# A change to a kernel

A Trainium2 kernel in raw Bass. Each change is traced through the code before it is run; then its result is given, and at the end why.

## The inputs

The reference program's inputs, by name, type and shape:

~~~text
L0_attn_x: float32 [2, 2048, 256]
L0_attn_Wq: float32 [256, 256]
L0_attn_bq: float32 [256]
L0_attn_Wk: float32 [256, 256]
L0_attn_bk: float32 [256]
L0_attn_Wv: float32 [256, 256]
L0_attn_bv: float32 [256]
L0_attn_Wo: float32 [256, 256]
L0_attn_bo: float32 [256]
L0_ffn_w_g: float32 [256, 8]
L0_ffn_c_fc: float32 [8, 256, 1024]
L0_ffn_c_proj: float32 [8, 1024, 256]
L0_c: float32 [2, 256]
L0_wmod: float32 [256, 1536]
~~~

## The kernel

This version passes the check below. Parts that the changes do not touch are left out, as marked.

~~~python
from contextlib import ExitStack
import numpy as np
import concourse.bass as bass
from concourse import mybir
B, T, D = 2, 2048, 256
N = B * T
H, DH = 16, 16
BH = B * H
NE, HID = 8, 1024
P = 128
TT = N // P
KC = D // P
CAP = int(2 * 1.25 * N / NE)
CAP += CAP % 2
SLOTS = NE * CAP
BLK = 256
NB = CAP // BLK
assert NB * BLK == CAP
TRASH = SLOTS + BLK
XROWS = TRASH + 2 * N
EPS = 1e-5
QT = 8
UQ = QT * P
NKT = T // P
VW = 32
KS = 6 * DH
PRO = 65
ROUTER_AT = 33000
PU = 33
def adaln_block(nc, x, wqk, bqk, wv, bv, wo, bo, wg, cfc, cproj, c, wmod, trig, consts, out):
    f32, bf16, i32, f32r = mybir.dt.float32, mybir.dt.bfloat16, mybir.dt.int32, mybir.dt.float32r
    ALU, ACT, AX = mybir.AluOpType, mybir.ActivationFunctionType, mybir.AxisListType
    qs = nc.dram_tensor("q_parts", [BH, 3 * DH, T], bf16, kind="Internal").ap()
    ks = nc.dram_tensor("k_parts", [BH, 3 * DH, T], bf16, kind="Internal").ap()
    os_ = nc.dram_tensor("o_heads", [BH, DH + 1, T], f32, kind="Internal").ap()
    linv = nc.dram_tensor("inv_sums", [BH, T], f32, kind="Internal").ap()
    xe = nc.dram_tensor("x_slots", [XROWS, D], f32, kind="Internal").ap()
    ye = nc.dram_tensor("y_slots", [SLOTS, D], f32, kind="Internal").ap()
    ctx = ExitStack()
    with ctx:
        def sb(name, shape, dt=f32, stack=ctx):
            return stack.enter_context(nc.sbuf_tensor(name, shape, dt))
        def sem(name):
            return ctx.enter_context(nc.semaphore(name))
# ... lines 45 to 51 left out
        GA, GB, CB, SB = range(4)
# ... lines 53 to 63 left out
        att = ExitStack()
        vall = sb("vall", [P, BH, NKT, DH + 1], stack=att)
        stk = sb("stk", [P, 4, T], bf16, att)
        qmx, kmx = stk[0:KS, 0:2, :], stk[0:KS, 2:4, :]
        qex = sb("qex", [KS + 3, 2, T], bf16, att)
        kex = sb("kex", [KS + 3, 2, T], bf16, att)
        vst = sb("vst", [P, 2, NKT, VW], stack=att)
        pr = sb("pr", [P, 4, UQ], stack=att)
        osb = sb("osb", [P, 2, 256], stack=att)
        zero = osb[:].rearrange("p a n -> p (a n)")
        mxp = sb("mxp", [P, 2, QT, 4], stack=att)
        nm = sb("nm", [P, 2, QT], stack=att)
        nmr = sb("nmr", [P, 2, 2, QT], stack=att)
        nil = sb("nil", [P, QT], stack=att)
        nmp = sb("nmp", [P, 2, 3, QT], bf16, att)
        nms = sb("nms", [3 * QT, 2, P], bf16, att)
# ... lines 80 to 101 left out
        ls = sb("ls", [P, 256], stack=epi)
        cxT = sb("cxT", [P, KC, T], stack=epi)
# ... lines 104 to 129 left out
        ps = ctx.enter_context(nc.psum_tensor("ps", [P, 8, 512], f32))
        bank = [ps[:, b, :] for b in range(8)]
        names = """c_in w_in x_in0 x_in1 x_in2 x_in3 zero_set zero_out v_one
            sil_exp sil_rep modc_mm bc_mm mod_done dch pch ach std_in std_out xn_done xT_mm hT_done
            qk_mm qk_used v_mm v_used r_done hi_done mid_in mid_done lo_in lo_done parts_out0 parts_out1 idb
            mxld0 mxld1 exld0 exld1 item mxfree nm_done nmp_done shift0 shift1
            vst_done st_mm p_done pv_mm o_done oout0 oout1
            bo_mm bo_done l_in l_rec l_out lb_in cx_pool cx_dve wo_mm x1_done xn2_done h2_dve h2_pool
            h2T_mm h2T_done lg_mm lg_out
            ex_in ex_done oh_done cum_mm idx_done slots_in wt_in wt_hi wt_done xr_in0 xr_in1 tx_mm xT_hi xT_sb
            fc_mm hh_done ht_done hl_done pj_mm y_done y_out0 y_out1 g_in0 g_in1 g_in2 g_in3 comb out_done""".split()
        S = {n: sem(n) for n in names}
        block = ctx.enter_context(nc.Block())
        def turned(i, u):
            if isinstance(i, int) and 4 * i + u == 0:
                return 33
            quiet = isinstance(i, int) and 4 * i + u == 2 * BH - 1
            return v1(i, 4 * PU, PRO + PU * (u - 1) + (1 if quiet else 11))
        def v1(i, a, c_):
            return i * a + c_
        NBODY = BH // 2
        SPLIT = NBODY // B
        TB = TT // B
        @block.sync
        def _(sp):
# ... lines 155 to 170 left out
            ZN = TRASH // P * D // 512
# ... lines 172 to 183 left out
            for par in range(2):
                sp.wait_ge(S[f"parts_out{par}"], 4 * 12 * 16)
            def load_stacks(qd, kd, par, head, sm):
                for dst, scr, q in ((qd, qs, True), (kd, ks, False)):
                    sp.dma_start(dst[0:48, par, :], scr[head, :, :]).then_inc(sm, 16)
                    src = scr[head, 0:32, :] if q else scr[head, 16:48, :]
                    sp.dma_start(dst[48:80, par, :], src).then_inc(sm, 16)
                    src = scr[head, 0:16, :] if q else scr[head, 32:48, :]
                    sp.dma_start(dst[80:96, par, :], src).then_inc(sm, 16)
            def shift(par, half, count):
                sp.wait_ge(S["mxfree"], count)
                dst = qex[KS:KS + 3, par, UQ * half:UQ * half + UQ].rearrange("r (t q) -> r t q", t=QT)
                sp.dma_start(dst, nms[:, half, :]).then_inc(S[f"shift{half}"], 16)
            load_stacks(qmx, kmx, 0, 0, S["mxld0"])
            load_stacks(qmx, kmx, 1, 1, S["mxld1"])
            load_stacks(qex, kex, 0, 0, S["exld0"])
            shift(0, 0, turned(0, 0))
            def body(i, last):
                for n in range(2):
                    head = i * 2 + n
                    final = last and n == 1
                    if not last:
                        sp.wait_ge(S["item"], v1(i, 4 * PU, PRO + 2 * PU * n))
                        load_stacks(qmx, kmx, n, i * 2 + (n + 2), S[f"mxld{n}"])
                    if not final:
                        if n or not isinstance(i, int):
                            sp.wait_ge(S["st_mm"], v1(i, 64, 32 * n))
                        load_stacks(qex, kex, 1 - n, i * 2 + (n + 1), S[f"exld{1 - n}"])
                    shift(n, 1, turned(i, 2 * n + 1))
                    for half in range(2):
                        if half == 1 and not final:
                            pass
                        sp.wait_ge(S["o_done"], v1(i, 4, 2 * n + half + 1))
                        for g in range(4):
                            q0 = UQ * half + 256 * g
                            sp.dma_start(os_[head, :, q0:q0 + 256],
                                         osb[32 * g:32 * g + DH + 1, half, :]).then_inc(S[f"oout{half}"], 16)
                        if half == 0 and not final:
                            shift(1 - n, 0, turned(i, 2 * n + 2))
            with sp.Fori(0, NBODY - 1) as i:
                body(i, False)
            body(NBODY - 1, True)
            sp.wait_ge(S["slots_in"], 2 * TT * 16)
            def load_rows_at(par, blk):
                sp.dma_start(xr[:, par], xe.rearrange("(g t p) d -> g p t d", p=P, t=2)[blk]) \
                    .then_inc(S[f"xr_in{par}"], 16)
            load_rows_at(0, 0)
            load_rows_at(1, 1)
            def moe_body(i, last):
                for e in range(2):
                    for b in range(NB):
                        n = e * NB + b
                        if not (last and n >= 2 * NB - 1):
                            sp.wait_ge(S["tx_mm"], v1(i, 2 * NB, n + 1))
                            load_rows_at(n % 2, i * (2 * NB) + (n + 2))
                        sp.wait_ge(S["y_done"], v1(i, 4 * NB, 2 * n + 2))
                        sp.dma_start(ye.rearrange("(g t p) d -> g p t d", p=P, t=2)[i * (2 * NB) + n],
                                     yb[:, n % 2]).then_inc(S[f"y_out{n % 2}"], 16)
# ... lines 242 to 251 left out
        def _(dve):
            V = nc.vector
            chain = [0]
            def link(ins):
                chain[0] += 1
                ins.then_inc(S["dch"], 1)
                dve.wait_ge(S["dch"], chain[0])
# ... lines 259 to 288 left out
            V.tensor_copy(rep[:, :, 0, :], bv_s[:].unsqueeze(2).broadcast_to([P, KC, P])).then_inc(S["bo_done"], 1)
            dve.wait_ge(S["bo_mm"], 1)
            link(V.tensor_tensor(bob[:], bank[5][:, 0:D], bob[:], ALU.add))
            def norm_std(k, n0, n1):
                V.tensor_scalar(std[:, n0:n1], mv[:, n0:n1, 1], EPS, None, ALU.add).then_inc(S["std_in"], 1)
                dve.wait_ge(S["std_out"], k)
                link(V.reciprocal(rstd[:, n0:n1], std[:, n0:n1]))
# ... lines 296 to 301 left out
            def normed(g):
                if g >= 2:
                    dve.wait_ge(S["xT_mm"], 2 * (g - 1))
                for t in range(4):
                    n = 4 * g + t
                    V.tensor_scalar(xn[:, g % 2, t, :], xs[:, n, :], mv[:, n, 0:1], rstd[:, n:n + 1],
                                    ALU.subtract, ALU.mult).then_inc(S["xn_done"], 1)
            normed(0)
            dve.wait_ge(S["w_in"], 128)
            for g in range(8):
# ... lines 312 to 318 left out
                for s in range(2):
# ... lines 320 to 327 left out
                    link(V.tensor_tensor(rq[:, g % 2, 2 * s + 1], tq[:, 2], tq[:, 3], ALU.add))
                    V.engine_nop().then_inc(S["r_done"], 1) if False else None
                V.memset(stats[:, 0, 0:1], 0.0).then_inc(S["r_done"], 1)
            def reduce_item(i, c_, q, kq, par, first_of_unit, units_before):
                dve.wait_ge(S["item"], v1(i, 4 * PU, c_ + 1))
                if first_of_unit and (units_before is not None):
                    dve.wait_ge(S["nm_done"], units_before)
                V.reduce_max(mxp[:, par, q, kq:kq + 1], bank[4 + c_ % 2], AX.X).then_inc(S["mxfree"], 1)
            def unit_max(i, c_, par, count):
                dve.wait_ge(S["mxfree"], v1(i, 4 * PU, c_ + 1))
                V.tensor_reduce(nm[:, par, :], mxp[:, par], AX.X, ALU.max, negate=True).then_inc(S["nm_done"], 1)
            for k in range(32):
                reduce_item(0, k, k // 4, k % 4, 0, False, None)
            unit_max(0, 31, 0, 0)
            dve.wait_ge(S["item"], 33)
            V.tensor_copy(nms[:, 0, :], bank[4].bitcast(bf16)[0:3 * QT, 0:P]).then_inc(S["mxfree"], 1)
            for k in range(32):
                reduce_item(0, 33 + k, k // 4, k % 4, 1, False, None)
            unit_max(0, 64, 1, 0)
            def att_body(i, last):
                for u in range(4):
                    base = PRO + PU * u
                    quiet = last and u >= 2
                    for k in range(32):
                        if k == 10 and not (last and u == 3):
                            c_ = base + (0 if quiet else 10)
                            dve.wait_ge(S["item"], v1(i, 4 * PU, c_ + 1))
                            par = (u + 1) % 2
                            src = bank[4 + c_ % 2].bitcast(bf16)[0:3 * QT, 0:P]
                            heads = (u + 1) // 2
                            dve.wait_ge(S[f"shift{par}"], v1(i, 32, 16 * heads)) \
                                if (heads or not isinstance(i, int)) else None
                            V.tensor_copy(nms[:, par, :], src).then_inc(S["mxfree"], 1)
                        if not quiet:
                            c_ = base + k + (k >= 10)
                            if k == 0:
                                dve.wait_ge(S["nm_done"], v1(i, 4, u + 1))
                            reduce_item(i, c_, k // 4, k % 4, u % 2, False, None)
                        if u == 1 and k == 16 and isinstance(i, int) and i == SPLIT:
                            inv_sums(0)
                    if not quiet:
                        dve.wait_ge(S["nmp_done"], v1(i, 4, u + 1))
                        unit_max(i, base + 32, u % 2, 0)
            def inv_sums(b):
                dve.wait_ge(S["l_in"], 16 * (b + 1))
                V.reciprocal(ls[:], ls[:]).then_inc(S["l_rec"], 1)
            def batch_end(b):
                for t in range(TB * b, TB * b + TB):
                    dve.wait_ge(S["wo_mm"], t + 1)
                    y = t2[:, t % 2]
                    link(V.tensor_tensor(y[:, 0, :], bank[4 + t % 2][:, 0:D], bob[:], ALU.add))
                    link(V.tensor_tensor(y[:, 1, :], y[:, 0, :], bc[:, GA, b], ALU.mult))
                    V.tensor_tensor(xs[:, t, :], xs[:, t, :], y[:, 1, :], ALU.add).then_inc(S["x1_done"], 1)
                    dve.wait_ge(S["x1_done"], t + 1)
                    link(V.bn_stats(stats[:, t, :], xs[:, t, :]))
                    link(V.bn_aggr(mv[:, t, :], stats[:, t, :]))
                norm_std(2 + b, TB * b, TB * b + TB)
                for t in range(TB * b, TB * b + TB):
                    y = t2[:, t % 2]
                    if t % 2 and t > 1:
                        dve.wait_ge(S["h2_pool"], t // 2)
                    V.tensor_scalar(y[:, 0, :], xs[:, t, :], mv[:, t, 0:1], rstd[:, t:t + 1],
                                    ALU.subtract, ALU.mult).then_inc(S["xn2_done"], 1)
                    if t % 2 == 0:
                        dve.wait_ge(S["xn2_done"], t + 1)
                        link(V.tensor_tensor(y[:, 1, :], y[:, 0, :], bc[:, CB, b], ALU.mult))
                        V.tensor_tensor(h2[:, t, :], y[:, 1, :], bc[:, SB, b], ALU.add).then_inc(S["h2_dve"], 1)
                dve.wait_ge(S["lg_mm"], TB * b + TB)
                V.tensor_copy(lg[:, TB * b:TB * b + TB, :],
                              bank[6][:, 0:TB * NE].rearrange("p (t e) -> p t e", e=NE)).then_inc(S["lg_out"], 1)
# ... lines 398 to 406 left out
            V.tensor_tensor(cxT[:, 0, :], cxT[:, 0, :], lT[:, 0, :], ALU.mult).then_inc(S["cx_dve"], 1)
# ... lines 408 to 412 left out
            def over_e(a):
                return a.unsqueeze(2).broadcast_to([P, TT, NE])
            def over_t(a):
                return a.unsqueeze(1).broadcast_to([P, TT, NE])
            def pick(k, src):
                link(V.tensor_reduce(m12[:, k, :], src, AX.X, ALU.max))
                link(V.tensor_tensor(lw2[:], src, over_e(m12[:, k, :]), ALU.is_equal))
                link(V.tensor_tensor(lw2[:], lw2[:], over_t(iota_m8), ALU.mult))
                link(V.tensor_reduce(rk[:, 0, k, :], lw2[:], AX.X, ALU.min))
                link(V.tensor_tensor(oh[:, k], over_t(iota_m8), over_e(rk[:, 0, k, :]), ALU.is_equal))
# ... lines 423 to 464 left out
            def low_parts(i, n):
                for hf in range(2):
                    dve.wait_ge(S["ht_done"], v1(i, 4 * NB, 2 * n + hf + 1))
                    V.tensor_tensor(hdp[1][:, n % 2, 4 * hf:4 * hf + 4, :], hd[:, hf],
                                    hdp[0][:, n % 2, 4 * hf:4 * hf + 4, :].bitcast(f32), ALU.subtract) \
                        .then_inc(S["hl_done"], 1)
            def xt_out(i, n):
                dve.wait_ge(S["tx_mm"], v1(i, 2 * NB, n + 1))
                if not (isinstance(i, int) and i * 2 * NB + n < 2):
                    dve.wait_ge(S["fc_mm"], v1(i, 4 * NB, 2 * (n - 1)))
                src = bank[6 + n % 2].rearrange("p (k s) -> p k s", k=KC)
                V.tensor_copy(xTp[0][:, n % 2], src).then_inc(S["xT_hi"], 1)
                dve.wait_ge(S["xT_hi"], v1(i, 2 * NB, n + 1))
                V.tensor_tensor(xTp[1][:, n % 2], src, xTp[0][:, n % 2].bitcast(f32), ALU.subtract) \
                    .then_inc(S["xT_sb"], 1)
            def y_out(i, n):
                for t in range(2):
                    dve.wait_ge(S["pj_mm"], v1(i, 4 * NB, 2 * n + t + 1))
                    if t == 0 and not (isinstance(i, int) and i * 2 * NB + n < 2):
                        dve.wait_ge(S[f"y_out{n % 2}"], v1(i, 16 * NB, 16 * (n // 2)))
                    V.tensor_copy(yb[:, n % 2, t, :], bank[4 + t][:, 0:D]).then_inc(S["y_done"], 1)
            xt_out(0, 0)
            def moe_body(i, last):
                for n in range(2 * NB):
                    low_parts(i, n)
                    if not (last and n == 2 * NB - 1):
                        xt_out(i, n + 1)
                    y_out(i, n)
# ... lines 493 to 505 left out
        def _(act):
            A = nc.scalar
# ... lines 508 to 511 left out
            for g in range(8 + 1):
                if g < 8:
                    b = g // 4
                    for k in range(KC):
                        act.wait_ge(S["xT_mm"], 2 * g + k + 1)
                        if g >= 2:
                            act.wait_ge(S["v_mm"], g - 1)
                        if g == 0:
                            act.wait_ge(S["mod_done"], 1)
                        A.activation(hT[:, g % 2, k, :], bank[k], ACT.Identity, scale=modc[:, 1, k, b:b + 1],
                                     bias=modc[:, 0, k, b:b + 1]).then_inc(S["hT_done"], 1)
                if g >= 1:
                    m = g - 1
                    act.wait_ge(S["v_mm"], m + 1)
                    b, k0 = m // 4, m % 4 * 4
                    if m == 0:
                        act.wait_ge(S["v_one"], 4)
                    for j in range(2):
                        src = bank[6 + j].rearrange("p (t h d) -> p t h d", t=2, h=H)
                        for t in range(2):
                            A.activation(vall[:, b * H:(b + 1) * H, k0 + 2 * j + t, 0:DH], src[:, t],
                                         ACT.Copy).then_inc(S["v_used"], 1)
                    act.wait_ge(S["r_done"], m + 1)
                    if m >= 2:
                        act.wait_ge(S[f"parts_out{m % 2}"], 12 * 16 * (m // 2))
                    if m == 0:
                        act.wait_ge(S["bc_mm"], 4)
                    A.activation(parts[:, m % 2, 0], rq[:, m % 2], ACT.Copy).then_inc(S["hi_done"], 1)
                    act.wait_ge(S["mid_in"], m + 1)
                    A.activation(parts[:, m % 2, 1], rq[:, m % 2], ACT.Copy).then_inc(S["mid_done"], 1)
                    act.wait_ge(S["lo_in"], m + 1)
                    A.activation(parts[:, m % 2, 2], rq[:, m % 2], ACT.Copy).then_inc(S["lo_done"], 1)
            def exp_step(i, c_):
                act.wait_ge(S["st_mm"], v1(i, 64, c_ + 1))
                if not (isinstance(i, int) and i == 0 and c_ < 4):
                    act.wait_ge(S["pv_mm"], v1(i, 64, c_ - 3))
                s = c_ % 2
                A.activation(pr[:, c_ % 4, :], ps[:, 2 * s:2 * s + 2, :].rearrange("p a n -> p (a n)"), ACT.Exp,
                             scale=0.25).then_inc(S["p_done"], 1)
            def att_body(i, last, split=False):
                for u in range(4):
                    for k in range(NKT):
                        if not ((last or split) and u == 3 and k >= NKT - 2):
                            exp_step(i, NKT * u + k + 2)
                    act.wait_ge(S["pv_mm"], v1(i, 64, NKT * (u + 1)))
                    if not (isinstance(i, int) and i == 0 and u < 2):
                        act.wait_ge(S[f"oout{u % 2}"], v1(i, 128, 64 * (u // 2)))
                    A.activation(osb[:, u % 2, :], bank[6 + u % 2][:, 0:256], ACT.Copy).then_inc(S["o_done"], 1)
            def batch_end(b):
                n0 = TB * b
                act.wait_ge(S["std_in"], 2 + b)
                A.activation(std[:, n0:n0 + TB], std[:, n0:n0 + TB], ACT.Sqrt).then_inc(S["std_out"], 1)
                for t in range(n0, n0 + TB):
                    act.wait_ge(S["h2T_mm"], t + 1)
                    if t >= 2:
                        act.wait_ge(S["lg_mm"], t - 1)
                    A.activation(h2T[:, t % 2], bank[4 + t % 2][:, 0:D].rearrange("p (k n) -> p k n", k=KC),
                                 ACT.Copy).then_inc(S["h2T_done"], 1)
            act.wait_ge(S["zero_out"], 16 * (TRASH // P * D // 512))
            exp_step(0, 0)
            exp_step(0, 1)
# ... lines 573 to 582 left out
            batch_end(1)
            act.wait_ge(S["ex_in"], 1)
            A.activation(lw[:], lw2[:], ACT.Exp).then_inc(S["ex_done"], 1)
            def gelu(i, n):
                for hf in range(2):
                    act.wait_ge(S["fc_mm"], v1(i, 4 * NB, 2 * n + hf + 1))
                    if hf == 0 and not (isinstance(i, int) and i * 2 * NB + n < 2):
                        act.wait_ge(S["pj_mm"], v1(i, 4 * NB, 2 * (n - 1)))
                    src = ps[:, 2 * hf:2 * hf + 2, :].rearrange("p a n -> p (a n)")
                    A.activation(hdp[0][:, n % 2, 4 * hf:4 * hf + 4, :].rearrange("p m s -> p (m s)"), src,
                                 ACT.Gelu).then_inc(S["hh_done"], 1)
                    if not (isinstance(i, int) and i * 2 * NB + n < 1):
                        act.wait_ge(S["hl_done"], v1(i, 4 * NB, 2 * (n - 1) + hf + 1))
                    act.wait_ge(S["hh_done"], v1(i, 4 * NB, 2 * n + hf + 1))
                    A.activation(hd[:, hf].rearrange("p m s -> p (m s)"), src, ACT.Gelu).then_inc(S["ht_done"], 1)
# ... lines 598 to 603 left out
        def _(pool):
            G = nc.gpsimd
            for g in range(8):
# ... lines 607 to 609 left out
                G.tensor_tensor(rq[:, g % 2], rq[:, g % 2], parts[:, g % 2, 1], ALU.subtract).then_inc(S["lo_in"], 1)
            def split_max(i, count, par):
                if not (isinstance(i, int) and i == 0 and count <= 2):
                    pool.wait_ge(S["mxfree"], turned(i, count - 3))
                pool.wait_ge(S["nm_done"], v1(i, 4, count))
                chn = lambda ins, k: (ins.then_inc(S["pch"], 1), pool.wait_ge(S["pch"], v1(i, 16, 4 * (count - 1) + k)))
                chn(G.tensor_tensor(nmp[:, par, 0], nm[:, par], nil[:], ALU.add), 1)
                chn(G.tensor_tensor(nmr[:, par, 0], nm[:, par], nmp[:, par, 0], ALU.subtract), 2)
                chn(G.tensor_tensor(nmp[:, par, 1], nmr[:, par, 0], nil[:], ALU.add), 3)
                chn(G.tensor_tensor(nmr[:, par, 1], nmr[:, par, 0], nmp[:, par, 1], ALU.subtract), 4)
                G.tensor_tensor(nmp[:, par, 2], nmr[:, par, 1], nil[:], ALU.add).then_inc(S["nmp_done"], 1)
            def stage_values(i, n, head):
                G.tensor_copy(vst[:, n, :, 0:DH + 1], vall[:, head]).then_inc(S["vst_done"], 1)
            pool.wait_ge(S["v_used"], 32)
            pool.wait_ge(S["v_one"], 4)
            stage_values(0, 0, 0)
            split_max(0, 1, 0)
            split_max(0, 2, 1)
            def att_body(i, last):
                for n in range(2):
                    if not (last and n == 1):
                        if not (isinstance(i, int) and i == 0 and n == 0):
                            pool.wait_ge(S["pv_mm"], v1(i, 64, 32 * n))
                        stage_values(i, 1 - n, i * 2 + (n + 1))
                    for half in range(2):
                        if not last or n == 0:
                            split_max(i, 2 * n + half + 3, half)
                        if isinstance(i, int) and i == SPLIT:
                            if n == 0 and half == 0:
                                load_sums(0)
                            elif n == 0:
                                load_outputs(0)
                            else:
                                normalise(0, n - 1 + half, range(4))
            def load_sums(b):
                for half in range(2):
                    pool.wait_ge(S[f"oout{half}"], (b + 1) * H * 4 * 16)
                pool.dma_start(ls[:], os_[b * H:(b + 1) * H, DH, :]).then_inc(S["l_in"], 16)
            def load_outputs(b):
                pool.wait_ge(S["l_rec"], b + 1)
                pool.dma_start(linv[b * H:(b + 1) * H, :], ls[:]).then_inc(S["l_out"], 16)
                pool.wait_ge(S["l_out"], 16 * (b + 1))
                if b:
                    pool.wait_ge(S["wo_mm"], TB * b)
                for k in range(KC):
                    h0 = b * H + 8 * k
                    pool.dma_start(cxT[:, k, :], os_[h0:h0 + 8, 0:DH, :]).then_inc(S["lb_in"], 16)
                    pool.dma_start(lT[:, k, :], linv[h0:h0 + 8, :].unsqueeze(1).broadcast_to([8, DH, T])) \
                        .then_inc(S["lb_in"], 16)
            def normalise(b, k, quarters):
                pool.wait_ge(S["lb_in"], 2 * 16 * KC * (b + 1))
                for q in quarters:
                    part = slice(512 * q, 512 * q + 512)
                    G.tensor_tensor(cxT[:, k, part], cxT[:, k, part], lT[:, k, part], ALU.mult) \
                        .then_inc(S["cx_pool"], 1)
            def batch_end(b):
                for t in range(TB * b + 1, TB * b + TB, 2):
                    pool.wait_ge(S["xn2_done"], t + 1)
                    y = t2[:, 1]
                    G.tensor_tensor(y[:, 1, :], y[:, 0, :], bc[:, CB, b], ALU.mult).then_inc(S["ach"], 1)
                    pool.wait_ge(S["ach"], t // 2 + 1)
                    G.tensor_tensor(h2[:, t, :], y[:, 1, :], bc[:, SB, b], ALU.add).then_inc(S["h2_pool"], 1)
            w1v = cfc.rearrange("e (k p) n -> e p k n", p=P)
            w2v = cproj.rearrange("e (k p) n -> e p k n", p=P)
            def load_weights(e):
                if e:
                    pool.wait_ge(S["wt_done"], 2 * e)
                pool.dma_start(stg[:, 0, :].rearrange("p (k n) -> p k n", k=KC), w1v[e]).then_inc(S["wt_in"], 16)
                pool.dma_start(stg[:, 1, :].rearrange("p (k n) -> p k n", n=D), w2v[e]).then_inc(S["wt_in"], 16)
            def split_weights(e):
                pool.wait_ge(S["wt_in"], 32 * (e + 1))
                if e >= 2:
                    pool.wait_ge(S["pj_mm"], 2 * NB * (e - 1))
                for j, w in enumerate((w1p, w2p)):
                    hi, lo = (w[c_][:, e % 2].rearrange("p k n -> p (k n)") for c_ in range(2))
                    G.tensor_copy(hi, stg[:, j, :]).then_inc(S["wt_hi"], 1)
                    pool.wait_ge(S["wt_hi"], 2 * e + j + 1)
                    G.tensor_tensor(lo, stg[:, j, :], hi.bitcast(f32), ALU.subtract).then_inc(S["wt_done"], 1)
            att_body(0, False)
            with pool.Fori(1, SPLIT) as i:
                att_body(i, False)
            att_body(SPLIT, False)
            batch_end(0)
            with pool.Fori(SPLIT + 1, NBODY - 1) as i:
                att_body(i, False)
            att_body(NBODY - 1, True)
            load_sums(1)
            load_outputs(1)
            normalise(1, 1, range(2, 4))
            pool.wait_ge(S["o_done"], 2 * BH)
            pool.wait_ge(S["lb_in"], 2 * 16 * KC * B)
            load_weights(0)
            batch_end(1)
# ... lines 703 to 714 left out
            for par in range(2):
                pool.wait_ge(S[f"y_out{par}"], NE * NB // 2 * 16)
            for t in range(TT):
                if t >= 4:
# ... lines 719 to 724 left out
        def _(pe):
            M = nc.tensor.matmul
# ... lines 727 to 735 left out
            for j, src in ((GA, 2), (GB, 5), (CB, 4), (SB, 3)):
# ... lines 737 to 740 left out
                m.then_inc(S["bc_mm"], 1)
            pe.wait_ge(S["bo_done"], 1)
            for k in range(KC):
                m = M(bank[5][:, 0:D], rep[:, k, 0, :], wo_s[:, k, :], start=(k == 0), stop=(k == KC - 1))
            m.then_inc(S["bo_mm"], 1)
            pe.wait_ge(S["mod_done"], 1)
            pe.wait_ge(S["w_in"], 128)
# ... lines 748 to 767 left out
                    for k in range(KC):
                        m = M(bank[6 + t // 2][:, D * (t % 2):D * (t % 2) + D], hT[:, g % 2, k, P * t:P * t + P],
                              wv_s[:, k, :], start=(k == 0), stop=(k == KC - 1))
                m.then_inc(S["v_mm"], 1)
            def score(i, par, item, q, kq, free):
                if free:
                    pe.wait_ge(S["mxfree"], v1(i, 4 * PU, item - 1))
                M(bank[4 + item % 2], qmx[:, par, P * q:P * q + P], kmx[:, par, 512 * kq:512 * kq + 512],
                  start=True, stop=True).then_inc(S["item"], 1)
            def turn(i, item, par, count):
                pe.wait_ge(S["nmp_done"], v1(i, 4, count))
                pe.wait_ge(S["mxfree"], v1(i, 4 * PU, item - 1))
                nc.tensor.transpose(bank[4 + item % 2].bitcast(bf16)[0:3 * QT, 0:P],
                                    nmp[:, par].rearrange("p c t -> p (c t)"), identb[:]).then_inc(S["item"], 1)
            def scoresT(i, c_):
                n, half, k = c_ // 32 % 2, c_ // NKT % 2, c_ % NKT
                if not (isinstance(i, int) and i == 0 and c_ < 2):
                    pe.wait_ge(S["p_done"], v1(i, 64, c_ - 1))
                s = c_ % 2
                for j in range(2):
                    q0 = UQ * half + 512 * j
                    m = M(bank[2 * s + j], kex[:, n, P * k:P * k + P], qex[:, n, q0:q0 + 512], start=True, stop=True)
                m.then_inc(S["st_mm"], 1)
            def unit_ready(i, c_):
                n, half = c_ // 32 % 2, c_ // NKT % 2
                if half == 0:
                    pe.wait_ge(S[f"exld{n}"], v1(i, 96, 96 * (c_ // 64 + 1)))
                pe.wait_ge(S[f"shift{half}"], v1(i, 32, 16 * (c_ // 32 + 1)))
            def weigh(i, c_):
                n, unit, k = c_ // 32 % 2, c_ // NKT % 2, c_ % NKT
                pe.wait_ge(S["p_done"], v1(i, 64, c_ + 1))
                if k == 0 and not (isinstance(i, int) and i == 0 and c_ < 32):
                    pe.wait_ge(S["o_done"], v1(i, 4, c_ // NKT - 1))
                if k == 0 and unit == 0:
                    pe.wait_ge(S["vst_done"], v1(i, 2, n + 1))
                for g in range(4):
                    m = M(bank[6 + unit][32 * g:32 * g + VW, 0:256], vst[:, n, k, :],
                          pr[:, c_ % 4, 256 * g:256 * g + 256], start=(k == 0), stop=(k == NKT - 1),
                          tile_position=(0, 32 * g))
                m.then_inc(S["pv_mm"], 1)
            pe.wait_ge(S["mxld0"], 96)
            pe.wait_ge(S["idb"], 1)
            pe.wait_ge(S["r_done"], 8)
            for k in range(32):
                score(0, 0, k, k // 4, k % 4, k >= 2)
            turn(0, 32, 0, 1)
            for k in range(32):
                score(0, 0, 33 + k, QT + k // 4, k % 4, True)
            unit_ready(0, 0)
            pe.wait_ge(S["v_one"], 4)
            pe.wait_ge(S["v_used"], 32)
            scoresT(0, 0)
            def att_body(i, last):
                for u in range(4):
                    n, half = u // 2, u % 2
                    quiet = last and u >= 2
                    base = PRO + PU * u
                    for k in range(NKT):
                        c_ = NKT * u + k
                        if not (last and c_ == 63):
                            if k == NKT - 1:
                                unit_ready(i, c_ + 1)
                            scoresT(i, c_ + 1)
                        if not quiet:
                            if k == 0 and half == 0:
                                pe.wait_ge(S[f"mxld{1 - n}"], v1(i, 96, 96 * (n + 1)))
                            m = 2 * k
                            score(i, 1 - n, base + m + (m >= 10), QT * half + m // 4, m % 4, True)
                        weigh(i, c_)
                        if not quiet:
                            m = 2 * k + 1
                            score(i, 1 - n, base + m + (m >= 10), QT * half + m // 4, m % 4, True)
                        if k == 4 and not (last and u == 3):
                            turn(i, base + (0 if quiet else 10), (u + 1) % 2, u + 2)
            def logits(t):
                pe.wait_ge(S["h2T_done"], t + 1)
                for k in range(KC):
                    m = M(bank[6][:, NE * (t % TB):NE * (t % TB) + NE], h2T[:, t % 2, k, :], wg_s[:, k, :],
                          start=(k == 0), stop=(k == KC - 1))
                m.then_inc(S["lg_mm"], 1)
            def batch_end(b):
                n0 = TB * b
                items = PRO + PU * 4 * (SPLIT + 1) if b == 0 else PRO + PU * (2 * BH - 2) + 1
                pe.wait_ge(S["mxfree"], items)
                pe.wait_ge(S["o_done"], 4 * SPLIT + 3 if b == 0 else 2 * BH - 1)
                pe.wait_ge(S["cx_pool"], 8 + 2 * b)
                if b:
                    pe.wait_ge(S["cx_dve"], 2)
                for t in range(n0, n0 + TB):
                    if t >= n0 + 2:
                        pe.wait_ge(S["x1_done"], t - 1)
                    for k in range(KC):
                        m = M(bank[4 + t % 2][:, 0:D], cxT[:, k, P * (t - n0):P * (t - n0) + P], wo_s[:, k, :],
                              start=(k == 0), stop=(k == KC - 1))
                    m.then_inc(S["wo_mm"], 1)
                for t in range(n0, n0 + TB):
                    pe.wait_ge(S["h2_pool" if t % 2 else "h2_dve"], t // 2 + 1)
                    pe.wait_ge(*((S["h2T_done"], t - 1) if t >= n0 + 2 else (S["x1_done"], n0 + TB)))
                    for k in range(KC):
                        m = nc.tensor.transpose(bank[4 + t % 2][:, P * k:P * k + P], h2[:, t, P * k:P * k + P],
                                                ident)
                    m.then_inc(S["h2T_mm"], 1)
                    if t > n0:
                        logits(t - 1)
                logits(n0 + TB - 1)
                pe.wait_ge(S["lg_out"], b + 1)
# ... lines 874 to 883 left out
            ohf = oh[:].rearrange("p k t e -> p (k t e)")
            M(bank[5], tri, ohf, start=True, stop=True).then_inc(S["cum_mm"], 1)
            M(bank[6], onesm[:], ohf, start=True, stop=True).then_inc(S["cum_mm"], 1)
            def turn_rows(i, n):
                pe.wait_ge(S[f"xr_in{n % 2}"], v1(i, 16 * NB, 16 * (n // 2 + 1)))
                if not (isinstance(i, int) and i * 2 * NB + n < 2):
                    pe.wait_ge(S["xT_sb"], v1(i, 2 * NB, n - 1))
                for k in range(KC):
                    for t in range(2):
                        m = nc.tensor.transpose(bank[6 + n % 2][:, BLK * k + P * t:BLK * k + P * t + P],
                                                xr[:, n % 2, t, P * k:P * k + P], ident)
                m.then_inc(S["tx_mm"], 1)
            pe.wait_ge(S["idx_done"], 1)
            turn_rows(0, 0)
            PAIRS = ((0, 0), (0, 1), (1, 0))
# ... lines 899 to 935 left out
_ORDER = ["x", "wqk", "bqk", "wv", "bv", "wo", "bo", "wg", "cfc", "cproj", "c", "wmod", "trig", "consts"]
def kernel(L0_attn_x, L0_attn_Wq, L0_attn_bq, L0_attn_Wk, L0_attn_bk, L0_attn_Wv, L0_attn_bv, L0_attn_Wo,
# ... lines 938 to 945 left out
    ang = np.tile((np.arange(T, dtype=np.float32)[:, None] * inv[None]).T, (H, 1))
# ... lines 947 to 963 left out
    args = [nc.dram_tensor(k, arrays[k].shape, mybir.dt.from_np(arrays[k].dtype), kind="ExternalInput").ap()
            for k in _ORDER]
    out = nc.dram_tensor("out", (B, T, D), mybir.dt.float32, kind="ExternalOutput").ap()
# ... lines 967 to 970 left out
~~~

## The check

Each version is built for the chip and then run in the instruction-level simulator with its race detector on. The run must end, and the outputs must be finite and agree with the reference within bounds. A version can fail by a data race, a semaphore race, a deadlock, NaN or inf, wrong values, a read of memory that it has not written, or a refusal by the build. The simulator fills memory that was never written with NaN and refuses most reads of bytes that still belong to an earlier tile.

## Change 1, to the kernel above

~~~diff
--- before.py
+++ after.py
@@ -32,7 +32,7 @@
     ALU, ACT, AX = mybir.AluOpType, mybir.ActivationFunctionType, mybir.AxisListType
     qs = nc.dram_tensor("q_parts", [BH, 3 * DH, T], bf16, kind="Internal").ap()
     ks = nc.dram_tensor("k_parts", [BH, 3 * DH, T], bf16, kind="Internal").ap()
-    os_ = nc.dram_tensor("o_heads", [BH, DH + 1, T], f32, kind="Internal").ap()
+    os_ = nc.dram_tensor("o_heads", [2, BH, DH + 1, T], f32, kind="Internal").ap()
     linv = nc.dram_tensor("inv_sums", [BH, T], f32, kind="Internal").ap()
     xe = nc.dram_tensor("x_slots", [XROWS, D], f32, kind="Internal").ap()
     ye = nc.dram_tensor("y_slots", [SLOTS, D], f32, kind="Internal").ap()
@@ -69,8 +69,8 @@
         kex = sb("kex", [KS + 3, 2, T], bf16, att)
         vst = sb("vst", [P, 2, NKT, VW], stack=att)
         pr = sb("pr", [P, 4, UQ], stack=att)
-        osb = sb("osb", [P, 2, 256], stack=att)
-        zero = osb[:].rearrange("p a n -> p (a n)")
+        osb = sb("osb", [P, 512], stack=att)
+        zero = osb[:]
         mxp = sb("mxp", [P, 2, QT, 4], stack=att)
         nm = sb("nm", [P, 2, QT], stack=att)
         nmr = sb("nmr", [P, 2, 2, QT], stack=att)
@@ -134,7 +134,7 @@
             qk_mm qk_used v_mm v_used r_done hi_done mid_in mid_done lo_in lo_done parts_out0 parts_out1 idb
             mxld0 mxld1 exld0 exld1 item mxfree nm_done nmp_done shift0 shift1
             vst_done st_mm p_done pv_mm o_done oout0 oout1
-            bo_mm bo_done l_in l_rec l_out lb_in cx_pool cx_dve wo_mm x1_done xn2_done h2_dve h2_pool
+            bo_mm bo_done l_in l_rec l_out lb_in cx_in cx_pool cx_dve wo_mm x1_done xn2_done h2_dve h2_pool
             h2T_mm h2T_done lg_mm lg_out
             ex_in ex_done oh_done cum_mm idx_done slots_in wt_in wt_hi wt_done xr_in0 xr_in1 tx_mm xT_hi xT_sb
             fc_mm hh_done ht_done hl_done pj_mm y_done y_out0 y_out1 g_in0 g_in1 g_in2 g_in3 comb out_done""".split()
@@ -211,13 +211,11 @@
                         load_stacks(qex, kex, 1 - n, i * 2 + (n + 1), S[f"exld{1 - n}"])
                     shift(n, 1, turned(i, 2 * n + 1))
                     for half in range(2):
-                        if half == 1 and not final:
-                            pass
                         sp.wait_ge(S["o_done"], v1(i, 4, 2 * n + half + 1))
                         for g in range(4):
-                            q0 = UQ * half + 256 * g
-                            sp.dma_start(os_[head, :, q0:q0 + 256],
-                                         osb[32 * g:32 * g + DH + 1, half, :]).then_inc(S[f"oout{half}"], 16)
+                            q0 = UQ * half + 512 * (g % 2)
+                            sp.dma_start(os_[g // 2, head, :, q0:q0 + 512],
+                                         osb[32 * g:32 * g + DH + 1, :]).then_inc(S[f"oout{half}"], 16)
                         if half == 0 and not final:
                             shift(1 - n, 0, turned(i, 2 * n + 2))
             with sp.Fori(0, NBODY - 1) as i:
@@ -332,7 +330,7 @@
                 dve.wait_ge(S["item"], v1(i, 4 * PU, c_ + 1))
                 if first_of_unit and (units_before is not None):
                     dve.wait_ge(S["nm_done"], units_before)
-                V.reduce_max(mxp[:, par, q, kq:kq + 1], bank[4 + c_ % 2], AX.X).then_inc(S["mxfree"], 1)
+                V.reduce_max(mxp[:, par, q, kq:kq + 1], bank[4 + c_ % 3], AX.X).then_inc(S["mxfree"], 1)
             def unit_max(i, c_, par, count):
                 dve.wait_ge(S["mxfree"], v1(i, 4 * PU, c_ + 1))
                 V.tensor_reduce(nm[:, par, :], mxp[:, par], AX.X, ALU.max, negate=True).then_inc(S["nm_done"], 1)
@@ -340,20 +338,23 @@
                 reduce_item(0, k, k // 4, k % 4, 0, False, None)
             unit_max(0, 31, 0, 0)
             dve.wait_ge(S["item"], 33)
-            V.tensor_copy(nms[:, 0, :], bank[4].bitcast(bf16)[0:3 * QT, 0:P]).then_inc(S["mxfree"], 1)
+            V.tensor_copy(nms[:, 0, :], bank[4 + 32 % 3].bitcast(bf16)[0:3 * QT, 0:P]).then_inc(S["mxfree"], 1)
             for k in range(32):
                 reduce_item(0, 33 + k, k // 4, k % 4, 1, False, None)
-            unit_max(0, 64, 1, 0)
             def att_body(i, last):
                 for u in range(4):
                     base = PRO + PU * u
                     quiet = last and u >= 2
                     for k in range(32):
+                        if k == 3 and not (last and u == 3):
+                            if not (isinstance(i, int) and i == 0 and u == 0):
+                                dve.wait_ge(S["nmp_done"], v1(i, 4, u))
+                            unit_max(i, base - 1, (u + 1) % 2, 0)
                         if k == 10 and not (last and u == 3):
                             c_ = base + (0 if quiet else 10)
                             dve.wait_ge(S["item"], v1(i, 4 * PU, c_ + 1))
                             par = (u + 1) % 2
-                            src = bank[4 + c_ % 2].bitcast(bf16)[0:3 * QT, 0:P]
+                            src = bank[4 + c_ % 3].bitcast(bf16)[0:3 * QT, 0:P]
                             heads = (u + 1) // 2
                             dve.wait_ge(S[f"shift{par}"], v1(i, 32, 16 * heads)) \
                                 if (heads or not isinstance(i, int)) else None
@@ -365,11 +366,8 @@
                             reduce_item(i, c_, k // 4, k % 4, u % 2, False, None)
                         if u == 1 and k == 16 and isinstance(i, int) and i == SPLIT:
                             inv_sums(0)
-                    if not quiet:
-                        dve.wait_ge(S["nmp_done"], v1(i, 4, u + 1))
-                        unit_max(i, base + 32, u % 2, 0)
             def inv_sums(b):
-                dve.wait_ge(S["l_in"], 16 * (b + 1))
+                dve.wait_ge(S["l_in"], 32 * (b + 1))
                 V.reciprocal(ls[:], ls[:]).then_inc(S["l_rec"], 1)
             def batch_end(b):
                 for t in range(TB * b, TB * b + TB):
@@ -544,7 +542,7 @@
             def exp_step(i, c_):
                 act.wait_ge(S["st_mm"], v1(i, 64, c_ + 1))
                 if not (isinstance(i, int) and i == 0 and c_ < 4):
-                    act.wait_ge(S["pv_mm"], v1(i, 64, c_ - 3))
+                    act.wait_ge(S["pv_mm"], v1(i, 32, c_ // 2 - 1))
                 s = c_ % 2
                 A.activation(pr[:, c_ % 4, :], ps[:, 2 * s:2 * s + 2, :].rearrange("p a n -> p (a n)"), ACT.Exp,
                              scale=0.25).then_inc(S["p_done"], 1)
@@ -553,10 +551,10 @@
                     for k in range(NKT):
                         if not ((last or split) and u == 3 and k >= NKT - 2):
                             exp_step(i, NKT * u + k + 2)
-                    act.wait_ge(S["pv_mm"], v1(i, 64, NKT * (u + 1)))
-                    if not (isinstance(i, int) and i == 0 and u < 2):
-                        act.wait_ge(S[f"oout{u % 2}"], v1(i, 128, 64 * (u // 2)))
-                    A.activation(osb[:, u % 2, :], bank[6 + u % 2][:, 0:256], ACT.Copy).then_inc(S["o_done"], 1)
+                    act.wait_ge(S["pv_mm"], v1(i, 32, NKT // 2 * (u + 1)))
+                    if not (isinstance(i, int) and i == 0 and u == 0):
+                        act.wait_ge(S[f"oout{(u + 1) % 2}"], v1(i, 128, 64 * ((u + 1) // 2)))
+                    A.activation(osb[:], bank[7], ACT.Copy).then_inc(S["o_done"], 1)
             def batch_end(b):
                 n0 = TB * b
                 act.wait_ge(S["std_in"], 2 + b)
@@ -629,10 +627,10 @@
                 for n in range(2):
                     if not (last and n == 1):
                         if not (isinstance(i, int) and i == 0 and n == 0):
-                            pool.wait_ge(S["pv_mm"], v1(i, 64, 32 * n))
+                            pool.wait_ge(S["pv_mm"], v1(i, 32, 16 * n))
                         stage_values(i, 1 - n, i * 2 + (n + 1))
                     for half in range(2):
-                        if not last or n == 0:
+                        if (not last or n == 0) and not (isinstance(i, int) and i == SPLIT and n + half == 2):
                             split_max(i, 2 * n + half + 3, half)
                         if isinstance(i, int) and i == SPLIT:
                             if n == 0 and half == 0:
@@ -644,7 +642,11 @@
             def load_sums(b):
                 for half in range(2):
                     pool.wait_ge(S[f"oout{half}"], (b + 1) * H * 4 * 16)
-                pool.dma_start(ls[:], os_[b * H:(b + 1) * H, DH, :]).then_inc(S["l_in"], 16)
+                for half in range(2):
+                    if half:
+                        pool.wait_ge(S["l_in"], 32 * b + 16)
+                    pool.dma_start(ls[:], os_[half, b * H:(b + 1) * H, DH, :],
+                                   accum_op=ALU.add if half else ALU.bypass).then_inc(S["l_in"], 16)
             def load_outputs(b):
                 pool.wait_ge(S["l_rec"], b + 1)
                 pool.dma_start(linv[b * H:(b + 1) * H, :], ls[:]).then_inc(S["l_out"], 16)
@@ -653,7 +655,11 @@
                     pool.wait_ge(S["wo_mm"], TB * b)
                 for k in range(KC):
                     h0 = b * H + 8 * k
-                    pool.dma_start(cxT[:, k, :], os_[h0:h0 + 8, 0:DH, :]).then_inc(S["lb_in"], 16)
+                    pool.dma_start(cxT[:, k, :], os_[0, h0:h0 + 8, 0:DH, :]).then_inc(S["cx_in"], 16)
+                pool.wait_ge(S["cx_in"], 16 * KC * (b + 1))
+                for k in range(KC):
+                    h0 = b * H + 8 * k
+                    pool.dma_start(cxT[:, k, :], os_[1, h0:h0 + 8, 0:DH, :], accum_op=ALU.add).then_inc(S["lb_in"], 16)
                     pool.dma_start(lT[:, k, :], linv[h0:h0 + 8, :].unsqueeze(1).broadcast_to([8, DH, T])) \
                         .then_inc(S["lb_in"], 16)
             def normalise(b, k, quarters):
@@ -690,6 +696,7 @@
                 att_body(i, False)
             att_body(SPLIT, False)
             batch_end(0)
+            split_max(SPLIT, 6, 1)
             with pool.Fori(SPLIT + 1, NBODY - 1) as i:
                 att_body(i, False)
             att_body(NBODY - 1, True)
@@ -771,13 +778,13 @@
                 m.then_inc(S["v_mm"], 1)
             def score(i, par, item, q, kq, free):
                 if free:
-                    pe.wait_ge(S["mxfree"], v1(i, 4 * PU, item - 1))
-                M(bank[4 + item % 2], qmx[:, par, P * q:P * q + P], kmx[:, par, 512 * kq:512 * kq + 512],
+                    pe.wait_ge(S["mxfree"], v1(i, 4 * PU, item - 2))
+                M(bank[4 + item % 3], qmx[:, par, P * q:P * q + P], kmx[:, par, 512 * kq:512 * kq + 512],
                   start=True, stop=True).then_inc(S["item"], 1)
             def turn(i, item, par, count):
                 pe.wait_ge(S["nmp_done"], v1(i, 4, count))
-                pe.wait_ge(S["mxfree"], v1(i, 4 * PU, item - 1))
-                nc.tensor.transpose(bank[4 + item % 2].bitcast(bf16)[0:3 * QT, 0:P],
+                pe.wait_ge(S["mxfree"], v1(i, 4 * PU, item - 2))
+                nc.tensor.transpose(bank[4 + item % 3].bitcast(bf16)[0:3 * QT, 0:P],
                                     nmp[:, par].rearrange("p c t -> p (c t)"), identb[:]).then_inc(S["item"], 1)
             def scoresT(i, c_):
                 n, half, k = c_ // 32 % 2, c_ // NKT % 2, c_ % NKT
@@ -794,22 +801,22 @@
                     pe.wait_ge(S[f"exld{n}"], v1(i, 96, 96 * (c_ // 64 + 1)))
                 pe.wait_ge(S[f"shift{half}"], v1(i, 32, 16 * (c_ // 32 + 1)))
             def weigh(i, c_):
-                n, unit, k = c_ // 32 % 2, c_ // NKT % 2, c_ % NKT
-                pe.wait_ge(S["p_done"], v1(i, 64, c_ + 1))
-                if k == 0 and not (isinstance(i, int) and i == 0 and c_ < 32):
-                    pe.wait_ge(S["o_done"], v1(i, 4, c_ // NKT - 1))
-                if k == 0 and unit == 0:
+                n, unit, k = c_ // 32 % 2, c_ // NKT, c_ % NKT
+                pe.wait_ge(S["p_done"], v1(i, 64, c_ + 2))
+                if k == 0 and not (isinstance(i, int) and i == 0 and unit == 0):
+                    pe.wait_ge(S["o_done"], v1(i, 4, unit))
+                if k == 0 and unit % 2 == 0:
                     pe.wait_ge(S["vst_done"], v1(i, 2, n + 1))
                 for g in range(4):
-                    m = M(bank[6 + unit][32 * g:32 * g + VW, 0:256], vst[:, n, k, :],
-                          pr[:, c_ % 4, 256 * g:256 * g + 256], start=(k == 0), stop=(k == NKT - 1),
-                          tile_position=(0, 32 * g))
+                    odd, q0 = g // 2, 512 * (g % 2)
+                    m = M(bank[7][32 * g:32 * g + VW, :], vst[:, n, k + odd, :], pr[:, (c_ + odd) % 4, q0:q0 + 512],
+                          start=(k == 0), stop=(k == NKT - 2), tile_position=(0, 32 * g))
                 m.then_inc(S["pv_mm"], 1)
             pe.wait_ge(S["mxld0"], 96)
             pe.wait_ge(S["idb"], 1)
             pe.wait_ge(S["r_done"], 8)
             for k in range(32):
-                score(0, 0, k, k // 4, k % 4, k >= 2)
+                score(0, 0, k, k // 4, k % 4, k >= 3)
             turn(0, 32, 0, 1)
             for k in range(32):
                 score(0, 0, 33 + k, QT + k // 4, k % 4, True)
@@ -817,28 +824,33 @@
             pe.wait_ge(S["v_one"], 4)
             pe.wait_ge(S["v_used"], 32)
             scoresT(0, 0)
+            scoresT(0, 1)
             def att_body(i, last):
                 for u in range(4):
                     n, half = u // 2, u % 2
                     quiet = last and u >= 2
                     base = PRO + PU * u
-                    for k in range(NKT):
+                    for k in range(0, NKT, 2):
                         c_ = NKT * u + k
-                        if not (last and c_ == 63):
-                            if k == NKT - 1:
-                                unit_ready(i, c_ + 1)
-                            scoresT(i, c_ + 1)
-                        if not quiet:
-                            if k == 0 and half == 0:
-                                pe.wait_ge(S[f"mxld{1 - n}"], v1(i, 96, 96 * (n + 1)))
-                            m = 2 * k
-                            score(i, 1 - n, base + m + (m >= 10), QT * half + m // 4, m % 4, True)
-                        weigh(i, c_)
-                        if not quiet:
-                            m = 2 * k + 1
-                            score(i, 1 - n, base + m + (m >= 10), QT * half + m // 4, m % 4, True)
+                        def maxima(m):
+                            if not quiet:
+                                score(i, 1 - n, base + m + (m >= 10), QT * half + m // 4, m % 4, True)
+                        if not quiet and k == 0 and half == 0:
+                            pe.wait_ge(S[f"mxld{1 - n}"], v1(i, 96, 96 * (n + 1)))
+                        more = not (last and c_ == 62)
+                        if more:
+                            if k == NKT - 2:
+                                unit_ready(i, c_ + 2)
+                            scoresT(i, c_ + 2)
+                        maxima(2 * k)
+                        maxima(2 * k + 1)
                         if k == 4 and not (last and u == 3):
                             turn(i, base + (0 if quiet else 10), (u + 1) % 2, u + 2)
+                        if more:
+                            scoresT(i, c_ + 3)
+                        maxima(2 * k + 2)
+                        weigh(i, c_)
+                        maxima(2 * k + 3)
             def logits(t):
                 pe.wait_ge(S["h2T_done"], t + 1)
                 for k in range(KC):
@@ -849,7 +861,6 @@
                 n0 = TB * b
                 items = PRO + PU * 4 * (SPLIT + 1) if b == 0 else PRO + PU * (2 * BH - 2) + 1
                 pe.wait_ge(S["mxfree"], items)
-                pe.wait_ge(S["o_done"], 4 * SPLIT + 3 if b == 0 else 2 * BH - 1)
                 pe.wait_ge(S["cx_pool"], 8 + 2 * b)
                 if b:
                     pe.wait_ge(S["cx_dve"], 2)
~~~

### Trace

1. Inventory, in diff order.
   - `os_` gains a leading axis of 2.
   - `osb` becomes `[P, 512]`, the same 2 KiB per partition, and `zero` is all of it.
   - Semaphore `cx_in` is added.
   - SP stores 512 columns per group into `os_[g // 2, ...]`.
   - DVE reduces items from bank `4 + c_ % 3`; `unit_max` moves from the end of a unit to `k == 3` of the next; `l_in` goes to 32 per batch.
   - ACT: `pv_mm` thresholds are halved, there is one `osb`, and the copy reads `bank[7]`.
   - Pool: `pv_mm` thresholds are halved, one `split_max` moves after `batch_end(0)`, and accumulating DMAs fill `ls` and `cxT`.
   - PE: items rotate over three banks, `scoresT` runs two ahead, `weigh` handles a pair in bank 7, and `batch_end` loses its `o_done` wait.

2. Item banks. PRO = 65 and PU = 33, so base % 3 = 2 for every unit, and 4 * PU = 132 is a multiple of 3, so a loop-register trip rotates the same way. `score` waits `mxfree >= item - 2`, which is item - 3 reduced, the last holder of that bank. The first three need no wait among themselves (`k >= 3`). Turn item 32 lies in bank 6 on both sides (`4 + 32 % 3`).

3. Do PE and DVE number the items alike? At k = 0 PE issues m = 0..3, at k = 2 it issues 4..7, at k = 4 it issues 8 and 9, then the turn at base+10, then m = 10 as base+11. DVE takes the turn at its k = 10 and then `base + k + 1`. The numbers agree. In the last body's u = 2 both use base+0.

4. Bank 6 used to be a value accumulator, and now item 2 writes it before `pe.wait_ge(S["v_used"], 32)`. Can it overwrite a v product that ACT has not copied? PE first waits `mxld0 >= 96`. SP issues those loads only after both `parts_out` semaphores reach 4 * 12 * 16, the full count for eight groups. Group 7's parts are written by ACT after its four v copies in program order. The Trainium skill states ScalarE is strict FIFO, so a later ACT instruction's completion stands behind those copies. The SP store lines are left out, but the count of 768 per parity needs group 7's stores. This closes through a chain rather than a direct wait, and leaves a small doubt.

5. Deferred `unit_max`. Body 0, u = 0, k = 3: `mxfree >= 65`, reads `mxp` parity 1, gives `nm_done` 2. At u = 1, k = 0 the reuse of parity 1 waits `nm_done >= 2`. At u = 1, k = 3 it reads parity 0 and gives 3; u = 2 waits 3. Overwriting `nm` waits `nmp_done >= 4i + u`, the split of the value two units earlier. The total is 4 per body, with three in the last plus the preamble's one: 64, as before.

6. Can the turn starve? Turn u+2 waits for `split_max(u+2)`, which waits for `unit_max` at DVE k = 3, which needs items base..base+2. PE issues those at k = 0, before `weigh`. In the last u = 2 DVE reaches k = 3 without items. In an ordinary body Pool's count 6 waits for the next body's u = 0; the values that the next body's first `weigh` needs were staged earlier, at n = 1. No cycle.

7. Body SPLIT = 8. Count 6 would need DVE past `batch_end(0)`, which needs Pool's `h2_pool`. The guard `n + half == 2` skips it, and `split_max(SPLIT, 6, 1)` follows `batch_end(0)` on Pool. DVE's k = 3 in body 9 waits `nmp_done >= 36`, which is count 4 of body 8, already done. Counts 3, 4 and 5 stay inside the body, so the turn at u = 3 can run.

8. Pairs. `exp_step(c_)` waits `c_ // 2 - 1` pairs: c_ = 4 waits 1, c_ = 17 waits 7, c_ = 65 waits 31, each the pair holding c_ - 4. `weigh(c_)` waits `p_done >= c_ + 2`, covering both slots. The matmuls with g = 0, 1 read slot `c_ % 4` with `vst` k, and g = 2, 3 the next slot with k + 1. Start is at k = 0 and stop at 14, each in its own 32-partition quadrant, with 512 fp32 columns, one bank exactly. The Trainium skill gives 512 as the moving limit for all dtypes.

9. Unit boundary. PE at c_ = 14 issues scores 16 and 17 (needing `p_done` 15 and 16), then weighs pair 14. ACT does exps 16 and 17, then waits `pv_mm >= 8` and copies bank 7. Pair 16 waits `o_done >= 1`. At c_ = 62 of SPLIT, score 65 needs `p_done` 64, which exp 63 gives without the two skipped exps. The resumption calls are left out; either indexing would give a consistent threshold. In the last trip `more` is false at 62.

10. Single `osb`. Unit 1 waits `oout0 >= 64`, unit 2 waits `oout1 >= 64`, unit 3 waits `oout0 >= 128`, next u = 0 waits `oout1 >= 128(i+1)`. Each is the full count of the immediately preceding unit's four DMAs, so no store is still reading and counts cannot mix. Every `os_` column is written: q0 = 0, 512, 1024, 1536 for both halves of the leading axis.

11. Staging values. Pool waits 32i + 16n pairs, the end of the head that held the slot. SP's `st_mm` thresholds still count single chunks, and `scoresT` still increments once each.

12. Accumulation. `ls` is loaded, `l_in >= 32b + 16` is awaited, then the add goes out; DVE waits 32(b+1). `cxT` waits `cx_in >= 32(b+1)` before its adds, and `lb_in` still totals 64 per batch. The Trainium skill allows accumulate on SWDGE and warns that another access to the same bytes must be awaited; these waits do that. Numerators and ones-column sums are added over the same even and odd halves, so the quotient is unchanged.

13. Removed `o_done` wait. It protected bank 6 as accumulator. Now `mxfree >= items` clears banks 4 to 6: in batch 0 all of body 8's items, in batch 1 the last turn. `lg_out` is awaited before items return to bank 6. Later uses of bank 7 follow the last copy through `oout1`, `load_sums(1)` and `cx_pool`.

14. Weighing. No count, bank or loop order failed. The riskiest new access is item 2's write of bank 6 ahead of the `v_used` wait; `mxld0` behind the full `parts_out` counts closes it through ACT's queue order. Accumulate onto a reshaped `ls` is a lesser risk. The forecast is a pass.

Verdict before the run: it passes the check (chance of passing: 80 in 100).

### Result

The version passed the check.

## Why change 1 passed

A near version deadlocked:

~~~text
DeadlockException: Deadlock detected!
simulate(): machine quiescent with 13 timeline(s) still parked — deadlock:
  The program has branches, so an instruction said to be still to come may never run.
  Core 0: PL is stuck at I-6628 (DMACopy, kernel.py:662): cx_in (Sem158) is 64 and must be >= 96. Everything found on this core that adds to it has run; PL I-6626 (DMACopy, kernel.py:658) is the last in program order.
  Core 0: ACT is stuck at I-5801 (Activation, kernel.py:561): std_in (Sem117) is 2 and must be >= 3. DVE I-3244 (TensorScalarPtr, kernel.py:291) would add 1, but comes 97 instructions after I-3066, where DVE is stuck.
[cut]
~~~

From that version to this one:

~~~diff
--- before.py
+++ after.py
@@ -657,5 +657,5 @@
                     h0 = b * H + 8 * k
                     pool.dma_start(cxT[:, k, :], os_[0, h0:h0 + 8, 0:DH, :]).then_inc(S["cx_in"], 16)
-                pool.wait_ge(S["cx_in"], 16 * KC * (2 * b + 1))
+                pool.wait_ge(S["cx_in"], 16 * KC * (b + 1))
                 for k in range(KC):
                     h0 = b * H + 8 * k
~~~

The accumulating load of `cxT` is the place the near version shows breaking. Pool first loads half 0 of `os_` into `cxT`, each DMA adding 16 to `cx_in`, then waits before `accum_op=ALU.add` reads and rewrites the same bytes.

With KC = 2, one call of `load_outputs` adds 32, so two batches give 32 and then 64. `16 * KC * (b + 1)` asks for exactly 32 and 64. The near line `16 * KC * (2 * b + 1)` asks for 32 in batch 0, which works, and 96 in batch 1, which nothing can supply. The message agrees: `cx_in` is 64 and must be >= 96, everything found that adds to it has run, and I-6626 is the last adder. Pool parks at I-6628, likely the first accumulating load of batch 1. ACT, parked on `std_in` >= 3 = 2 + b, is in `batch_end(1)`, a consequence.

The rule is code arithmetic: a wait must not exceed the sum of its increments. The wait itself is needed because the Trainium skill states that two DMAs are not ordered by queue, and that an accumulating DMA must wait for the earlier DMA's semaphore. Without it, a lost half is possible (not run).

On a chip. No chip run of this version is shown, and a pass in the simulator leaves that open.

The trace in hindsight. The forecast was right. Step 12 decided it for the line that the near version breaks: it recounts `cx_in >= 32(b+1)`, giving 32 and 64, which match the increments. The result settles the open doubt of step 4 for the simulator only. That chain rested on the left-out SP store lines. Step 9 rested on the left-out ACT calls after `exp_step(0, 1)`, and step 7 on the left-out place of DVE's `batch_end(0)`. The trace ranked item 2's write of bank 6 as riskiest; the near run's deadlock does not come from that access.

To carry over. When a load becomes a plain DMA followed by an accumulating one on a semaphore reused per batch, add up every increment through the last batch and compare each wait with it; a threshold right for batch 0 can be out of reach for batch 1.
